# A change to a kernel

A Trainium2 kernel in raw Bass. Each change is traced through the code before it is run; then its result is given, and at the end why.

## The inputs

From the reference program:

~~~python
kernel_name = 'mk_flamingo_gated_d1_seqx_r4_59f8c8'
~~~

The reference program's inputs, by name, type and shape:

~~~text
x: float32 [16, 112, 512]
ctx_1024: float32 [16, 375, 256]
g_xattn: float32 [1]
g_ffn: float32 [1]
L0_xattn_Wq: float32 [512, 512]
L0_xattn_bq: float32 [512]
L0_xattn_Wk: float32 [256, 512]
L0_xattn_bk: float32 [512]
L0_xattn_Wv: float32 [256, 512]
L0_xattn_bv: float32 [512]
L0_xattn_Wkv_dca: float32 [256, 1024]
L0_xattn_bkv_dca: float32 [1024]
L0_xattn_qn_w: float32 [32]
L0_xattn_qn_b: float32 [32]
L0_xattn_kn_w: float32 [32]
L0_xattn_kn_b: float32 [32]
L0_xattn_kn_dca_w: float32 [32]
L0_xattn_kn_dca_b: float32 [32]
L0_xattn_Wo: float32 [512, 512]
L0_xattn_bo: float32 [512]
L0_ffn_Wg: float32 [2, 512]
L0_ffn_W0a: float32 [1024, 512]
L0_ffn_b0a: float32 [1024]
L0_ffn_W0b: float32 [512, 1024]
L0_ffn_b0b: float32 [512]
L0_ffn_W1a: float32 [1024, 512]
L0_ffn_b1a: float32 [1024]
L0_ffn_W1b: float32 [512, 1024]
L0_ffn_b1b: float32 [512]
~~~

## The kernel

This version passes the check below. Parts that the changes do not touch are left out, as marked.

~~~python
from contextlib import ExitStack
import concourse.bass as bass
from concourse import mybir
F32 = mybir.dt.float32
F32R = mybir.dt.float32r
F16 = mybir.dt.float16
ALU = mybir.AluOpType
ACT = mybir.ActivationFunctionType
AX = mybir.AxisListType
P = 128
B, T, C = 16, 112, 512
S, CK, DCA = 375, 256, 16
H, HD = 16, 32
M = S - DCA
SCALE = HD ** -0.5
EPS_HEAD, EPS_ROW = 1e-6, 1e-5
F = 1024
KC, KK, KF = C // P, CK // P, F // P
ROWS = [P, P, M - 2 * P]
KEYS = [P, P, S - 2 * P]
G = 4
NG = H // G
UNIT = 64.0
VW = 66
# ... lines 25 to 33 left out
CHAIN = ["K0", "Q", "K1", "K2"]
class Step:
    def __init__(self, b, parity, parts, base):
        self.b, self.parity, self.base = b, parity, base
        self.a, self.c, self.d, self.e = (x in parts for x in "acde")
# ... lines 39 to 43 left out
    def before(self, use):
        bank = self.bank(use)
        return self.base[bank] + sum(self.bank(u) == bank for u in self.uses[:self.uses.index(use)])
    def after(self):
        return [self.base[k] + sum(self.bank(u) == k for u in self.uses) for k in range(BANKS)]
def at_least(eng, sem, value):
# ... lines 50 to 55 stand in the diff
    st = Step(-1, 1, "ae", st.after())
    body(st)
    st = Step(0, 0, "ace", st.after())
# ... lines 59 to 61 left out
    with eng.Fori(0, PAIRS) as i:
# ... lines 63 to 69 left out
    st = Step(B - 3, 1, "acde", [start[k] + 2 * PAIRS * per[k] for k in range(BANKS)])
    body(st)
    st = Step(B - 2, 0, "acd", st.after())
    body(st)
    st = Step(B - 1, 1, "cd", st.after())
    body(st)
    body(Step(B, 0, "d", st.after()))
class Chain:
    def __init__(self, eng, sem, per_turn=0):
        self.eng, self.sem, self.n, self.base, self.per_turn = eng, sem, 0, 0, per_turn
    def enter(self, i):
        self.before, self.n, self.base = self.n, 0, i * self.per_turn + self.n
# ... lines 82 to 84 left out
    def link(self, ins):
        ins.then_inc(self.sem, 1)
        self.n += 1
        self.eng.wait_ge(self.sem, self.base + self.n)
def one(n, size):
    return slice(n * size, (n + 1) * size) if isinstance(n, int) else bass.ds(n * size, size)
def transfers(n, par, more):
    return n * 8 + (16 * more - 8 * par)
def heads(ap):
    return ap.rearrange("p (h d) -> p h d", d=HD)
def build(nc, a, out):
    x1_dram = nc.dram_tensor("x1_scratch", (B * T, C + 2), F32, kind="Internal").ap()
    vd_dram = nc.dram_tensor("vd_scratch", (B * DCA, H * VW), F32, kind="Internal").ap()
    with ExitStack() as whole:
        def sem(name):
            return whole.enter_context(nc.semaphore(name))
        def sbuf(name, shape, dt=F32):
            return whole.enter_context(nc.sbuf_tensor(name, shape, dt))
# ... lines 103 to 108 stand in the diff
            w = {n: [asb(f"{n}_{part}", [P, k, C], F32R) for part in ("hi", "lo")]
                 for n, k in (("wq", KC), ("wk", KK), ("wv", KK), ("wo", KC))}
# ... lines 111 to 120 stand in the diff
        def sem(name):
            return ctx.enter_context(nc.semaphore(name))
        def bank(name):
            return ctx.enter_context(nc.psum_tensor(name, [P, 512], F32))
        ND = B * DCA // P
        raw = {n: sb(f"raw_{n}", [P, k, C]) for n, k in
               (("wq", KC), ("wk", KK), ("wkd", KK), ("wv", KK), ("wvd", KK), ("wo", KC))}
        bkd, bvd = sb("bkd", [P, C]), sb("bvd", [P, C])
        vd = sb("vd", [P, ND, H, VW])
        kd_w, kd_b = sb("kd_w", [P, HD]), sb("kd_b", [P, HD])
        wd = {n: [sb(f"{n}_{part}", [P, KK, C], F32R) for part in ("hi", "lo")] for n in ("wkd", "wvd")}
        yd = sb("yd", [P, KK, B, DCA])
        yd_hi, yd_lo = sb("yd_hi", [P, KK, B * DCA], F32R), sb("yd_lo", [P, KK, B * DCA], F32R)
        mean = sb("mean", [P, KC * H])
# ... lines 135 to 145 stand in the diff
        centered = sem("prep_centered")
        kd_ready, vd_ready, kd_used, vd_used = (sem(n) for n in ("kd_ready", "vd_ready", "kd_used", "vd_used"))
        added, squared, var_ready, y_ready = (sem(n) for n in ("pre_added", "pre_squared", "pre_var", "pre_y"))
        vd_stored, pooled = sem("vd_stored"), sem("pool_prepared")
        stacked, turned, kept = sem("pre_stacked"), sem("pre_turned"), sem("pre_kept")
        order = ["wkd", "yd", "wvd", "wk", "wv", "wo", "wq"]
        source = {n: raw[n][:, :, :] for n in raw}
        source["yd"] = yd[:, :, :, :].rearrange("p k b d -> p k (b d)")
        target = {**{n: w[n] for n in w}, **{n: wd[n] for n in wd}, "yd": (yd_hi, yd_lo)}
        with nc.Block() as block:
            @block.sync
            def _(sp):
                def load(name, dst, src):
                    sp.dma_start(dst, src).then_inc(loaded[name], 16)
                def wide(name):
                    return a[name].rearrange("(k p) n -> p k n", p=P)
                def spread(ap):
                    return ap.unsqueeze(0).to_broadcast([P, ap.shape[0]])
                load("wkd", raw["wkd"][:, :, :], wide("Wkv_dca")[:, :, 0:C])
                for k in range(KK):
                    load("yd", yd[:, k, :, :], a["ctxT"][:, k * P:(k + 1) * P, M:S].rearrange("b p d -> p b d"))
                load("bkd", bkd[:, :], spread(a["bkv_dca"][0:C]))
                load("wvd", raw["wvd"][:, :, :], wide("Wkv_dca")[:, :, C:2 * C])
                load("kd", kd_w[:, :], spread(a["kn_dca_w"]))
                load("kd", kd_b[:, :], spread(a["kn_dca_b"]))
                load("gates", gate_raw[:, 0:1], spread(a["g_xattn"]))
                load("gates", gate_raw[:, 1:2], spread(a["g_ffn"]))
                load("wk", raw["wk"][:, :, :], wide("Wk_heads"))
                load("wv", raw["wv"][:, :, :], wide("Wv_heads"))
                load("wo", raw["wo"][:, :, :], wide("Wo"))
                load("wq", raw["wq"][:, :, :], wide("Wq"))
                load("rows", rows["bq"][:, :], spread(a["bq"]))
                load("rows", rows["bk"][:, :], spread(a["bk_heads"]))
                load("rows", rows["bv"][:, :], spread(a["bv_heads"]))
                load("rows", bvd[:, :], spread(a["bkv_dca"][C:2 * C]))
# ... lines 181 to 186 stand in the diff
                sp.wait_ge(vd_stored, 16)
            @block.gpsimd
            def _(pool):
                nc.gpsimd.memset(identf[:, :], 0.0).then_inc(idents, 1)
                pool.wait_ge(idents, 1)
                nc.gpsimd.affine_select(out=identf[:, :], in_=identf[:, :], compare_op=ALU.not_equal, fill=1.0,
                                        base=0, pattern=[[-1, P]], channel_multiplier=1).then_inc(idents, 1)
                pool.wait_ge(idents, 2)
                nc.gpsimd.tensor_copy(identh[:, :], identf[:, :]).then_inc(idents, 1)
                pool.wait_ge(loaded["rows"], 16 * (5 + len(norms)))
# ... lines 197 to 202 stand in the diff
                    nc.gpsimd.tensor_tensor(target[name][1][:, :, :], source[name], target[name][0][:, :, :],
                                            ALU.subtract).then_inc(pooled, 1)
            @block.vector
            def _(dve):
                chain = Chain(dve, own)
                link = chain.link
                def center(ap, k):
                    m = mean[:, 0:k * H]
                    link(nc.vector.tensor_reduce(m, ap, AX.X, ALU.add))
                    link(nc.vector.tensor_scalar(m, m, -1.0 / HD, None, ALU.mult))
                    return nc.vector.tensor_tensor(ap, ap, m.unsqueeze(2).to_broadcast([P, k * H, HD]), ALU.add)
                link(nc.vector.memset(stack[:, :, 3 * HD:], 0.0))
                link(nc.vector.memset(stack[:, :, 3 * HD + 1:3 * HD + 4:2], UNIT))
                link(nc.vector.memset(vd[:, :, :, 0:HD + 1], 0.0))
                link(nc.vector.memset(vd[:, :, :, VW - 1:VW], 1.0))
                def center_weight(name):
                    k = KC if name == "wq" else KK
                    dve.wait_ge(loaded[name], 16)
                    center(raw[name][:, :, :].rearrange("p k (h d) -> p (k h) d", d=HD), k).then_inc(centered, 1)
                def low(name):
                    dve.wait_ge(loaded[name], 32 if name == "yd" else 16)
                    dve.wait_ge(hi_ready, order.index(name) + 1)
                    nc.vector.tensor_tensor(target[name][1][:, :, :], source[name], target[name][0][:, :, :],
                                            ALU.subtract).then_inc(lo_ready, 1)
                def take(t):
                    dve.wait_ge(kd_ready, t + 1)
                    nc.vector.tensor_tensor(kb[:, :], pk[:, :], bkd[:, :], ALU.add).then_inc(added, 1)
                    dve.wait_ge(vd_ready, t + 1)
                    nc.vector.tensor_copy(vd[:, t, :, HD + 1:2 * HD + 1], heads(pv[:, :])).then_inc(vd_used, 1)
# ... lines 232 to 236 left out
                def norm(t):
# ... lines 238 to 253 left out
                    nc.vector.tensor_tensor(stack[:, :, 2 * HD:3 * HD], heads(kn[:, :]), stack[:, :, 0:HD],
                                            ALU.subtract).then_inc(stacked, 1)
# ... lines 256 to 264 left out
                dve.wait_ge(loaded["bkd"], 16)
                link(center(heads(bkd[:, :]), 1))
                dve.wait_ge(loaded["kd"], 32)
# ... lines 268 to 274 left out
                dve.wait_ge(loaded["rows"], 16 * (5 + len(norms)))
# ... lines 276 to 283 left out
            def _(act):
                def hi(n):
                    name = order[n]
                    if name in ("wkd", "wk", "wq"):
                        act.wait_ge(centered, 1 + ("wkd", "wk", "wq").index(name))
                    else:
                        act.wait_ge(loaded[name], 32 if name == "yd" else 16)
                    nc.scalar.activation(target[name][0][:, :, :], source[name], ACT.Copy).then_inc(hi_ready, 1)
# ... lines 292 to 303 left out
                act.wait_ge(loaded["gates"], 32)
                nc.scalar.activation(gates[:, :], gate_raw[:, :], ACT.Tanh).then_inc(tanhs, 1)
# ... lines 306 to 315 left out
            def _(pe):
                def product(dst, name, t):
                    pairs = ((yd_hi, 0), (yd_hi, 1), (yd_lo, 0))
                    for n, (k, (y_part, part)) in enumerate((k, p) for k in range(KK) for p in pairs):
                        last = nc.tensor.matmul(dst[:, :], y_part[:, k, t * P:(t + 1) * P],
                                                wd[name][part][:, k, :], start=n == 0, stop=n == 3 * KK - 1)
                    return last
# ... lines 323 to 325 left out
                for t in range(ND):
# ... lines 327 to 329 left out
                    product(pk, "wkd", t).then_inc(kd_ready, 1)
                    product(pv, "wvd", t).then_inc(vd_ready, 1)
                for t in range(ND):
                    pe.wait_ge(stacked, t + 1)
                    for j in range(2):
                        if t:
                            pe.wait_ge(kept, 2 * (t - 1) + j + 1)
# ... lines 337 to 343 stand in the diff
        def sem(name):
            return ctx.enter_context(nc.semaphore(name))
        def bank(name):
# ... lines 347 to 352 left out
        x_hi, x_lo = sb("x_hi", [P, KC, T], F32R), sb("x_lo", [P, KC, T], F32R)
        bn, mv, xve, xln, xy, xr = (sb(n, [T, k]) for n, k in
                                    (("bn", 6), ("mv", 2), ("xve", 1), ("xln", 1), ("xy", 1), ("xr", 1)))
# ... lines 356 to 365 stand in the diff
        p = [[sb(f"p{i}{k}", [P, G * T]) for k in range(3)] for i in range(2)]
        ctxT_raw = sb("ctxT_raw", [VW, H, T])
        inv = sb("inv", [T, G, 2])
        cm, cd = sb("cm", [T, G, HD]), sb("cd", [T, G, HD])
        ctxn = sb("ctxn", [T, H, HD])
# ... lines 371 to 375 left out
        pv = bank("pv_acc")
        w_ready = [sem(f"work_ready{i}") for i in range(BANKS)]
        w_free = [sem(f"work_free{i}") for i in range(BANKS)]
        x_in, y_in, vd_in, x1_out = ([sem(f"{n}{i}") for i in range(2)] for n in ("x_in", "y_in", "vd_in", "x1_out"))
        consts = sem("consts_ready")
        own_v, own_a, own_p = sem("vector_own2"), sem("scalar_own2"), sem("pool_own2")
# ... lines 382 to 385 left out
        s = {n: sem(n) for n in names}
        def wait_free(pe, st, use):
            at_least(pe, w_free[st.bank(use)], st.before(use))
        def wait_ready(eng, st, use):
            eng.wait_ge(w_ready[st.bank(use)], st.before(use) + 1)
        def wait_read(pe, st, use):
            pe.wait_ge(w_free[st.bank(use)], st.before(use) + 1)
        def size_of(tile):
            return T if tile == "Q" else ROWS[int(tile[1])]
# ... lines 395 to 402 left out
        with nc.Block() as block:
            @block.sync
            def _(sp):
                def load(n, par):
                    at_least(sp, s["x_normed"], n - 1)
                    at_least(sp, s["xb_ready"], n - 1)
                    sp.dma_start(x_raw[par][:, :], a["x"].rearrange("b t c -> (b t) c")[one(n, T), :])\
                        .then_inc(x_in[par], 16)
                    at_least(sp, s["y_lo_ready"], n - 1)
                    sp.dma_start(y_raw[par][:, :, :], a["ctxT"].rearrange("b (k p) m -> p (b k) m", p=P)
                                 [:, one(n, KK), :]).then_inc(y_in[par], 16)
                def dca_values(n, par):
                    at_least(sp, s["pv_ready"], NG * (n - 1))
                    sp.dma_start(v_last[par][ROWS[2]:KEYS[2], :, :],
                                 vd_dram[one(n, DCA), :].rearrange("k (h v) -> k h v", h=H)).then_inc(vd_in[par], 16)
                def store(n, par):
                    sp.wait_ge(s["x1_ready"], n + 1)
                    sp.dma_start(x1_dram[one(n, T), :], x1[par][:, :]).then_inc(x1_out[par], 16)
                for par in range(2):
# ... lines 422 to 433 stand in the diff
                        store(i * 2 + par, par)
                        load(b + 3, par)
                        dca_values(b + 2, 1 - par)
# ... lines 437 to 440 left out
                for par in range(2):
                    sp.wait_ge(x1_out[par], 16 * (B // 2) + 1)
            @block.vector
            def _(dve):
# ... lines 445 to 454 stand in the diff
                    link(nv.bn_stats(bn[:, :], x_raw[par][:, :]))
                    nv.memset(xve[:, :], 0.0)
                    link(nv.bn_aggr(mv[:, :], bn[:, :]))
                    nv.tensor_scalar(xve[:, :], mv[:, 1:2], EPS_ROW, None, ALU.add).then_inc(s["x_var"], 1)
                def row_norm(n, par):
                    dve.wait_ge(s["x_rsqrt"], n + 1)
                    link(rstd(nv, link, xr[:, :], xve[:, :], xy[:, :]))
                    nv.tensor_scalar(xn[:, :], x_raw[par][:, :], mv[:, 0:1], xr[:, :], ALU.subtract, ALU.mult)\
                        .then_inc(s["x_normed"], 1)
                def add_bias(st, batch, tile):
                    m, kb = size_of(tile), kbs[CHAIN.index(tile) % 2]
                    at_least(dve, s["scaled"], place(batch, tile) - 1)
                    wait_ready(dve, st, tile)
                    nv.tensor_tensor(kb[0:m, :], work[st.bank(tile)][0:m, :],
                                     rows["bq" if tile == "Q" else "bk"][0:m, :], ALU.add)\
                        .then_inc(w_free[st.bank(tile)], 1)
                def head_var(batch, tile):
                    m, n, r = size_of(tile), place(batch, tile), rs[CHAIN.index(tile) % 2]
# ... lines 473 to 490 left out
                def shifts(b, g):
                    dve.wait_ge(s["top_free"], b * H + G * (g + 1))
# ... lines 493 to 497 left out
                def context(st, use, g):
# ... lines 499 to 503 left out
                    nv.tensor_tensor(cd[:, :, :], ct[:, :, HD + 1:VW - 1], inv[:, :, 1:2].to_broadcast(wide),
                                     ALU.mult).then_inc(w_free[st.bank(use)], 1)
                    link(nv.tensor_tensor(cm[:, :, :], cm[:, :, :], heads(rows["bv"][0:T, :])[:, G * g:G * g + G, :],
                                          ALU.add))
                    dve.wait_ge(w_free[st.bank(use)], st.before(use) + 1)
# ... lines 509 to 516 left out
                def body(st):
# ... lines 518 to 547 left out
                    if st.d:
# ... lines 549 to 552 left out
                        nv.scalar_tensor_tensor(out=x1[npar][:, 0:C], in0=work[st.bank("Wo")][0:T, :],
                                                scalar=gates[0:T, 0:1], in1=xb[npar][:, :],
                                                op0=ALU.mult, op1=ALU.add).then_inc(w_free[st.bank("Wo")], 1)
                    if st.e:
                        low_rows(st, "xT", x_lo, x_hi, s["x_hi_ready"], m + 1)
                    if st.d:
                        dve.wait_ge(w_free[st.bank("Wo")], st.before("Wo") + 1)
# ... lines 560 to 594 left out
            def _(act):
                chain = Chain(act, own_a, SCALAR_OWN)
                link = chain.link
                ns = nc.scalar
                act.preload_act_table_set("natural_log_exp_and_others")
                def square(st, batch, tile):
# ... lines 601 to 603 left out
                    ns.activation(sq[0:m, :], kbs[CHAIN.index(tile) % 2][0:m, :], ACT.Square).then_inc(s["squared"], 1)
                def guess(batch, tile):
# ... lines 606 to 608 left out
                    ns.activation(y[0:m, :], lnv[0:m, :], ACT.Exp, scale=-0.5).then_inc(s["rsqrt_ready"], 1)
                def high(batch, tile):
                    m, n = size_of(tile), place(batch, tile)
                    stack, second = stacks[tile], 2 * HD if tile == "Q" else HD
                    act.wait_ge(s["affine_ready"], n + 1)
                    ns.activation(stack[0:m, :, 0:HD], heads(ka[0:m, :]), ACT.Copy).then_inc(s["high_ready"], 1)
                    ns.activation(stack[0:m, :, second:second + HD], heads(ka[0:m, :]), ACT.Copy)\
                        .then_inc(s["copied_ready"], 1)
                def row_guess(n):
                    act.wait_ge(s["x_var"], n + 1)
                    link(ns.activation(xln[:, :], xve[:, :], ACT.Ln))
                    ns.activation(xy[:, :], xln[:, :], ACT.Exp, scale=-0.5).then_inc(s["x_rsqrt"], 1)
                def context_high(n, par):
                    act.wait_ge(y_in[par], transfers(n, par, 1))
                    ns.activation(y_hi[:, :, :], y_raw[par][:, :, :], ACT.Copy).then_inc(s["y_hi_ready"], 1)
                def copy_pv(b, g):
                    act.wait_ge(s["pv_ready"], b * NG + (g + 1))
                    ns.activation(ctxT_raw[:, G * g:G * g + G, :],
                                  pv[0:VW, 0:G * T].rearrange("v (h t) -> v h t", h=G), ACT.Copy)\
                        .then_inc(s["ctx_copied"], 1)
                def shift_rows(st, use, g):
                    par = st.parity if g else 1 - st.parity
                    wait_ready(act, st, use)
                    ns.activation(qT[par][3 * HD:P, G * g:G * g + G, :],
                                  work[st.bank(use)][3 * HD:P, :].bitcast(F16)[:, 0:G * T]
                                  .rearrange("p (h t) -> p h t", h=G), ACT.Copy).then_inc(w_free[st.bank(use)], 1)
                def exps(b, g):
                    at_least(act, s["pv_ready"], b * NG + (g - 1))
                    for k in range(3):
                        n = b * (3 * NG) + (3 * g + k)
                        act.wait_ge(s["score_ready"], n + 1)
                        ns.activation(p[g % 2][k][0:KEYS[k], :], score[(3 * g + k) % 2][0:KEYS[k], 0:G * T],
                                      ACT.Exp, scale=SCALE).then_inc(s["exp_ready"], 1)
# ... lines 642 to 648 stand in the diff
                    k, j = int(tile[2]), int(tile[3])
                    wait_ready(act, st, tile)
                    ns.activation(kT[1 - st.parity][:, 8 * j:8 * j + 8, k * P:k * P + ROWS[k]],
                                  halves(tile, st, ROWS[k]), ACT.Copy).then_inc(w_free[st.bank(tile)], 1)
                def query_copy(st, j):
                    use = f"qt{j}"
                    wait_ready(act, st, use)
                    ns.activation(qT[1 - st.parity][:, 8 * j:8 * j + 8, :], halves(use, st, T), ACT.Copy)\
                        .then_inc(w_free[st.bank(use)], 1)
                def high_rows(st, use, hi, done):
                    wait_ready(act, st, use)
                    ns.activation(hi[:, :, :].rearrange("p k t -> p (k t)"), work[st.bank(use)][:, 0:KC * T],
                                  ACT.Copy).then_inc(done, 1)
                def body(st):
                    n, npar, m = st.b + 1, 1 - st.parity, st.b + 2
# ... lines 664 to 729 left out
            def _(pool):
# ... lines 731 to 733 left out
                def affine(batch, tile):
                    m, n, k = size_of(tile), place(batch, tile), CHAIN.index(tile) % 2
                    kind = "qn" if tile == "Q" else "kn"
# ... lines 737 to 747 left out
                def low(batch, tile):
                    m, n = size_of(tile), place(batch, tile)
                    pool.wait_ge(s["high_ready"], n + 1)
                    at = HD if tile == "Q" else 2 * HD
                    ng.tensor_tensor(stacks[tile][0:m, :, at:at + HD], heads(ka[0:m, :]),
                                     stacks[tile][0:m, :, 0:HD], ALU.subtract).then_inc(s["low_ready"], 1)
# ... lines 754 to 758 left out
                def body(st):
                    n, npar, m = st.b + 1, 1 - st.parity, st.b + 2
                    if st.a:
                        low(n, "Q")
                        ng.tensor_copy(kT[npar][:, :, M:S],
                                       kdT[:, :, one(n, DCA)]).then_inc(s["kd_copied"], 1)
# ... lines 765 to 767 left out
                    if st.e:
                        context_low(m, st.parity)
# ... lines 770 to 775 left out
                    if st.a:
                        at_least(pool, s["x1_ready"], st.b)
                        pool.wait_ge(x_in[npar], transfers(n, npar, 1))
                        ng.tensor_tensor(xb[npar][:, :], x_raw[npar][:, :], rows["bo"][0:T, :], ALU.add)\
                            .then_inc(s["xb_ready"], 1)
                    if st.e:
# ... lines 782 to 792 stand in the diff
                nt = nc.tensor
                def three(dst, m, left, right, depth, cols):
                    parts = [(k, i, j) for k in range(depth) for i, j in ((0, 0), (0, 1), (1, 0))]
                    for n, (k, i, j) in enumerate(parts):
                        last = nt.matmul(dst, left[i][:, k, cols[0]:cols[0] + m], right[j][:, k, :],
                                         start=n == 0, stop=n == len(parts) - 1)
                    return last
                def turn_rows(st, use, src):
                    wait_free(pe, st, use)
                    for k in range(KC):
                        last = nt.transpose(work[st.bank(use)][:, k * T:(k + 1) * T], src[:, k * P:(k + 1) * P],
                                            identf[0:T, 0:T])
                    last.then_inc(w_ready[st.bank(use)], 1)
                def project(st, tile):
                    k = int(tile[1])
                    wait_free(pe, st, tile)
                    three(work[st.bank(tile)][0:ROWS[k], :], ROWS[k], (y_hi, y_lo), w["w" + tile[0].lower()], KK,
                          (k * P,)).then_inc(w_ready[st.bank(tile)], 1)
                def turn_stack(st, use, batch, tile, j):
# ... lines 812 to 815 left out
                    dst = halves(use, st, m)
                    for h in range(8):
                        last = nt.transpose(dst[:, h, :], stacks[tile][0:m, 8 * j + h, :], identh[0:m, 0:m])
                    last.then_inc(w_ready[st.bank(use)], 1)
# ... lines 820 to 825 left out
                def turn_shift(st, use, batch, g):
                    pe.wait_ge(s["shift_ready"], batch * NG + (g + 1))
                    wait_free(pe, st, use)
                    dst = work[st.bank(use)][3 * HD:P, :].bitcast(F16)
                    for h in range(G):
                        last = nt.transpose(dst[:, h * T:(h + 1) * T], shift[:, G * g + h, :], identh[0:T, 0:T])
                    last.then_inc(w_ready[st.bank(use)], 1)
                def scores(st, g, tiles):
                    for k in tiles:
                        n = st.b * (3 * NG) + (3 * g + k)
                        at_least(pe, s["exp_ready"], n - 1)
                        for h in range(G):
                            last = nt.matmul(score[(3 * g + k) % 2][0:KEYS[k], h * T:(h + 1) * T],
                                             kT[st.parity][:, G * g + h, k * P:k * P + KEYS[k]],
                                             qT[st.parity][:, G * g + h, :], start=True, stop=True)
                        last.then_inc(s["score_ready"], 1)
                def weigh(st, g):
                    pe.wait_ge(s["exp_ready"], st.b * (3 * NG) + 3 * (g + 1))
                    at_least(pe, s["ctx_copied"], st.b * NG + g)
                    if g == 0:
# ... lines 846 to 856 stand in the diff
                    wait_free(pe, st, use)
                    for h in range(G):
                        last = nt.transpose(work[st.bank(use)][0:T, h * VW:(h + 1) * VW],
                                            ctxT_raw[:, G * g + h, :], identf[0:VW, 0:VW])
                    last.then_inc(w_ready[st.bank(use)], 1)
                def body(st):
                    n, npar, m = st.b + 1, 1 - st.parity, st.b + 2
                    if st.c:
                        scores(st, 0, (0, 1))
                        tops(st.b, st.parity, 1, 2, 4)
# ... lines 867 to 920 left out
                    if st.e:
                        assert st.bank("Q") == st.bank("xT")
                        wait_free(pe, st, "Q")
                        pe.wait_ge(s["x_hi_ready"], m + 1)
                        three(work[st.bank("Q")][0:T, :], T, (x_hi, x_lo), w["wq"], KC, (0,))\
                            .then_inc(w_ready[st.bank("Q")], 1)
# ... lines 927 to 950 left out
                    if st.c:
                        weigh(st, 3)
# ... lines 953 to 964 stand in the diff
        def sem(name):
            return ctx.enter_context(nc.semaphore(name))
        def bank(name):
# ... lines 968 to 976 stand in the diff
        x3 = sb("x3_group", [T, G, C])
        x2 = sb("x2", [T, G, C])
        junk = sb("junk", [T, C])
# ... lines 980 to 989 left out
        names = ["w_hi_ready", "w_lo_ready", "pool_hi_ready", "pool_lo_ready", "rows_in", "stats_in", "x1_in", "out_done",
                 "rs_var", "rs_guess", "own_v3", "own_a3", "x2_ready", "biased", "based", "turned",
                 "t_hi_ready", "t_lo_ready", "hidden_ready", "act_ready", "h_ready", "down_ready", "result_free",
# ... lines 993 to 1000 stand in the diff
                return up_w[e][part][:, k, :]
            return down_w[e][part][:, 2 * k:2 * k + 2, :].rearrange("p k n -> p (k n)")
        def wait_split(pe, e, kind, k):
            n = chunks.index((e, kind, k))
            pe.wait_ge(s["w_lo_ready"], min(n + 1, FIRST))
            if n >= FIRST:
# ... lines 1007 to 1023 stand in the diff
                def load_group(g):
                    sp.dma_start(x1[:, :, :], x1_dram.rearrange("(b t) c -> t b c", t=T)[:, one(g, G), :])\
                        .then_inc(s["x1_in"], 16)
                def store_group(g):
                    for t in range(G):
                        sp.wait_ge(s["final"], g * G + (t + 1 + CREDIT["final"]))
                        sp.dma_start(out.rearrange("b t c -> (b t) c")[one(g * G + t, T), :], x3[:, t, :])\
                            .then_inc(s["out_done"], 16)
# ... lines 1032 to 1041 stand in the diff
                with sp.Fori(0, GROUPS - 1) as i:
                    sp.wait_ge(s["result_free"], i * G + G)
                    load_group(i + 1)
                    store_group(i)
                store_group(GROUPS - 1)
                sp.wait_ge(s["out_done"], GROUPS * 16 * G + 1)
            @block.vector
            def _(dve):
# ... lines 1050 to 1054 left out
                def norm_batch(g, t):
# ... lines 1056 to 1059 left out
                    nv.tensor_scalar(x2[:, t, :], row[:, 0:C], row[:, C:C + 1], rg[:, t:t + 1],
                                     ALU.subtract, ALU.mult).then_inc(s["x2_ready"], 1)
                    dve.wait_ge(s["x2_ready"], g * G + (t + 1))
                    link(nv.tensor_tensor_reduce(out=junk[:, :], in0=x2[:, t, :], in1=wg[:, :], scale=1.0,
                                                 scalar=0.0, op0=ALU.mult, op1=ALU.add,
                                                 accum_out=score[:, t:t + 1]))
                    nv.tensor_tensor(row[:, 0:C], row[:, 0:C], b1[:, :], ALU.add).then_inc(s["biased"], 1)
                def add_biases(g):
                    link(nv.tensor_scalar(scale[:, 0, :], score[:, :], 0.0, gates[0:T, 1:2], ALU.is_ge, ALU.mult))
                    link(nv.tensor_scalar(scale[:, 1, :], scale[:, 0, :], -1.0, gates[0:T, 1:2],
                                          ALU.mult, ALU.add))
                    dve.wait_ge(s["biased"], g * G + G)
                    for t in range(G):
                        nv.scalar_tensor_tensor(out=x1[:, t, 0:C], in0=b0[:, :], scalar=scale[:, 0, t:t + 1],
                                                in1=x1[:, t, 0:C], op0=ALU.mult, op1=ALU.add)\
                            .then_inc(s["based"], 1)
                def split_weights(n):
# ... lines 1077 to 1082 stand in the diff
                link(nv.tensor_tensor(rs[:, :], rs_y[:, :], rs_y[:, :], ALU.mult))
# ... lines 1084 to 1093 stand in the diff
                        dve.wait_ge(s["t_hi_ready"], n + 1)
                        nv.tensor_tensor(t_lo[:, :, t * T:(t + 1) * T],
                                         turn[t % 2][:, 0:KC * T].rearrange("p (k t) -> p k t", k=KC),
                                         t_hi[:, :, t * T:(t + 1) * T], ALU.subtract).then_inc(s["t_lo_ready"], 1)
                def split_hidden(g, q):
# ... lines 1099 to 1102 left out
                    nv.tensor_tensor(h_lo[:, q % SLOTS, :], act_out[q % 2][:, :], h_hi[:, q % SLOTS, :],
                                     ALU.subtract).then_inc(s["h_ready"], 1)
                def gather(g, e):
# ... lines 1106 to 1111 left out
                    for t in range(G):
                        nv.scalar_tensor_tensor(out=x3[:, t, :], in0=result[t][0:T, :],
                                                scalar=scale1[:, t:t + 1] if e else scale[:, 0, t:t + 1],
                                                in1=x3[:, t, :] if e else x1[:, t, 0:C],
                                                op0=ALU.mult, op1=ALU.add)\
# ... lines 1117 to 1119 left out
                def group(g, more):
# ... lines 1121 to 1127 left out
                            add_biases(g + 1)
                    if more:
                        low_tokens(g + 1)
# ... lines 1131 to 1138 stand in the diff
                    split_weights(n)
                add_biases(0)
                with dve.Fori(0, GROUPS - 1) as i:
# ... lines 1142 to 1146 left out
            def _(pool):
                for n in range(FIRST, FIRST + RAWS):
                    load_chunk(pool, n)
                for n in range(FIRST, len(chunks)):
                    hi, lo = (chunk(chunks[n], part) for part in range(2))
                    pool.wait_ge(w_in[n], 16)
                    nc.gpsimd.tensor_copy(hi, raw[n % RAWS][:, :]).then_inc(s["pool_hi_ready"], 1)
                    pool.wait_ge(s["pool_hi_ready"], n - FIRST + 1)
                    nc.gpsimd.tensor_tensor(lo, raw[n % RAWS][:, :], hi, ALU.subtract).then_inc(s["pool_lo_ready"], 1)
                    if n + RAWS < len(chunks):
                        load_chunk(pool, n + RAWS)
            @block.scalar
            def _(act):
                ns = nc.scalar
                act.sem_inc(s["act_ready"], CREDIT["act_ready"])
                def high_tokens(g):
                    for t in range(G):
                        act.wait_ge(s["turned"], g * G + (t + 1))
# ... lines 1165 to 1186 stand in the diff
                        act.wait_ge(s["hidden_ready"], n + 1)
                        act.wait_ge(s["h_ready"], n + (CREDIT["h_ready"] - 1))
                        ns.activation(act_out[q % 2][:, :], hidden[q % 2][:, 0:N],
# ... lines 1190 to 1197 left out
            def _(pe):
                nt = nc.tensor
                pe.sem_inc(s["down_ready"], CREDIT["down_ready"])
                def up(g, q):
# ... lines 1202 to 1204 left out
                    if f == 0:
                        wait_split(pe, e, "up", 3)
                    parts = [(k, x, y) for k in range(KC) for x, y in ((0, 0), (0, 1), (1, 0))]
                    for m, (k, x, y) in enumerate(parts):
                        last = nt.matmul(hidden[q % 2][:, 0:N], up_w[e][x][:, k, f * P:(f + 1) * P],
                                         (t_hi, t_lo)[y][:, k, :], start=m == 0, stop=m == len(parts) - 1)
                    last.then_inc(s["hidden_ready"], 1)
                def down(g, q):
                    e, f = q // KF, q % KF
                    pe.wait_ge(s["h_ready"], g * NQ + (q + 1 + CREDIT["h_ready"]))
                    if f % 2 == 0:
                        wait_split(pe, e, "down", f // 2)
# ... lines 1217 to 1221 left out
                    for t in range(G):
                        for x, y in ((0, 0), (0, 1), (1, 0)):
                            last = nt.matmul(result[t][0:T, :], (h_hi, h_lo)[x][:, q % SLOTS, t * T:(t + 1) * T],
                                             down_w[e][y][:, f, :], start=f == 0 and (x, y) == (0, 0),
                                             stop=f == KF - 1 and x == 1)
                    last.then_inc(s["down_ready"], 1)
                def turn_batch(g, t):
# ... lines 1229 to 1231 left out
                    for k in range(KC):
                        last = nt.transpose(turn[t % 2][:, k * T:(k + 1) * T], x2[:, t, k * P:(k + 1) * P],
                                            identf[0:T, 0:T])
                    last.then_inc(s["turned"], 1)
# ... lines 1236 to 1279 left out
~~~

## The check

Each version is built for the chip and then run in the instruction-level simulator with its race detector on. The run must end, and the outputs must be finite and agree with the reference within bounds. A version can fail by a data race, a semaphore race, a deadlock, NaN or inf, wrong values, a read of memory that it has not written, or a refusal by the build. The simulator fills memory that was never written with NaN and refuses most reads of bytes that still belong to an earlier tile.

## Change 1, to the kernel above

~~~diff
--- before.py
+++ after.py
@@ -50,6 +50,7 @@
     if not (isinstance(value, int) and value <= 0):
         eng.wait_ge(sem, value)
 PAIRS = (B - 4) // 2
+RAWS = 3
 def run_steps(eng, body, chain=None):
     st = Step(-2, 0, "e", [0] * BANKS)
     body(st)
@@ -103,6 +104,9 @@
         gates = sbuf("gates", [P, 2])
         identf = sbuf("identf", [P, P])
         identh = sbuf("identh", [P, P], F16)
+        late = {n: sbuf(n, [T, C]) for n in ("wg", "b0", "b1")}
+        raw = [sbuf(f"w_raw{i}", [P, F]) for i in range(RAWS)]
+        first_in = [sem(f"w_in{n}") for n in range(RAWS)]
         with ExitStack() as attention:
             def asb(name, shape, dt=F32):
                 return attention.enter_context(nc.sbuf_tensor(name, shape, dt))
@@ -111,10 +115,10 @@
             rows = {n: asb(f"row_{n}", [P, C]) for n in ("bq", "bk", "bv", "bo")}
             norms = {n: asb(f"row_{n}", [P, HD]) for n in ("qn_w", "qn_b", "kn_w", "kn_b")}
             kdT = asb("kdT", [P, H, B * DCA], F16)
-            prepare(nc, a, w, rows, norms, kdT, vd_dram, gates, identf, identh)
-            attend(nc, a, w, rows, norms, kdT, vd_dram, gates, identf, identh, x1_dram)
-        experts(nc, a, gates, identf, x1_dram, out)
-def prepare(nc, a, w, rows, norms, kdT, vd_dram, gates, identf, identh):
+            prepare(nc, a, w, rows, norms, late, kdT, vd_dram, gates, identf, identh)
+            attend(nc, a, w, rows, norms, kdT, vd_dram, gates, identf, identh, x1_dram, raw, first_in)
+        experts(nc, a, gates, late, identf, x1_dram, raw, first_in, out)
+def prepare(nc, a, w, rows, norms, late, kdT, vd_dram, gates, identf, identh):
     with ExitStack() as ctx:
         def sb(name, shape, dt=F32):
             return ctx.enter_context(nc.sbuf_tensor(name, shape, dt))
@@ -135,11 +139,11 @@
         kb, sq, kn = sb("kb", [P, C]), sb("sq", [P, C]), sb("kn", [P, C])
         ve, lnv, y, r = (sb(n, [P, H]) for n in ("ve", "lnv", "y", "r"))
         stack = sb("stack", [P, H, P], F16)
-        gate_raw = sb("gate_raw", [P, 2])
+        gate_raw, wg1 = sb("gate_raw", [P, 2]), sb("wg1", [T, C])
         pk, pv = bank("pk"), bank("pv")
         pt = [ctx.enter_context(nc.psum_tensor(f"pt{j}", [P, 8, P], F16)) for j in range(2)]
         loaded = {n: sem(f"loaded_{n}") for n in
-                  ("wkd", "yd", "bkd", "wvd", "wk", "wq", "wv", "wo", "kd", "rows", "gates")}
+                  ("wkd", "yd", "bkd", "wvd", "wk", "wq", "wv", "wo", "kd", "rows", "gates", "late")}
         idents, tanhs = sem("idents_ready"), sem("tanhs_ready")
         own, own_act = sem("vector_own"), sem("scalar_own")
         hi_ready, lo_ready = sem("prep_hi_ready"), sem("prep_lo_ready")
@@ -181,6 +185,10 @@
                 load("rows", rows["bo"][:, :], spread(a["bo"]))
                 for n in norms:
                     load("rows", norms[n][:, :], spread(a[n]))
+                load("late", late["wg"][:, :], a["Wg"][0:1, :].to_broadcast([T, C]))
+                load("late", wg1[:, :], a["Wg"][1:2, :].to_broadcast([T, C]))
+                load("late", late["b0"][:, :], a["b0b"].unsqueeze(0).to_broadcast([T, C]))
+                load("late", late["b1"][:, :], a["b1b"].unsqueeze(0).to_broadcast([T, C]))
                 sp.wait_ge(vd_used, ND)
                 sp.dma_start(vd_dram.rearrange("(t p) v -> p t v", p=P),
                              vd[:, :, :, :].rearrange("p t h v -> p t (h v)")).then_inc(vd_stored, 16)
@@ -197,6 +205,13 @@
                 nc.gpsimd.tensor_tensor(rows["bv"][:, :], rows["bv"][:, :], bvd[:, :], ALU.add).then_inc(pooled, 1)
                 pool.wait_ge(tanhs, 1)
                 nc.gpsimd.tensor_tensor(rows["bo"][:, :], rows["bo"][:, :], gates[:, 0:1].to_broadcast([P, C]),
+                                        ALU.mult).then_inc(pooled, 1)
+                pool.wait_ge(loaded["late"], 16 * 4)
+                nc.gpsimd.tensor_tensor(late["wg"][:, :], late["wg"][:, :], wg1[:, :], ALU.subtract).then_inc(pooled, 1)
+                nc.gpsimd.tensor_tensor(late["b0"][:, :], late["b0"][:, :], late["b1"][:, :], ALU.subtract)\
+                    .then_inc(pooled, 1)
+                pool.wait_ge(pooled, 4)
+                nc.gpsimd.tensor_tensor(late["b1"][:, :], late["b1"][:, :], gates[0:T, 1:2].to_broadcast([T, C]),
                                         ALU.mult).then_inc(pooled, 1)
                 for name in ("wv", "wo"):
                     pool.wait_ge(hi_ready, order.index(name) + 1)
@@ -337,7 +352,14 @@
                         for h in range(8):
                             last = nc.tensor.transpose(pt[j][:, h, :], stack[:, 8 * j + h, :], identh[:, :])
                         last.then_inc(turned, 1)
-def attend(nc, a, w, rows, norms, kdT, vd_dram, gates, identf, identh, x1_dram):
+CHUNKS = [(e, kind, k) for e in range(2) for kind in ("up", "down") for k in range(4)]
+def load_raw(eng, a, n, raw, w_in):
+    e, kind, k = CHUNKS[n]
+    src = a[f"W{e}aT"][k * P:(k + 1) * P, :] if kind == "up" else \
+        a[f"W{e}bT"][2 * k * P:2 * (k + 1) * P, :].rearrange("(j p) n -> p j n", p=P)
+    dst = raw[n % RAWS][:, :] if kind == "up" else raw[n % RAWS][:, :].rearrange("p (j n) -> p j n", j=2)
+    eng.dma_start(dst, src).then_inc(w_in[n], 16)
+def attend(nc, a, w, rows, norms, kdT, vd_dram, gates, identf, identh, x1_dram, raw, first_in):
     with ExitStack() as ctx:
         def sb(name, shape, dt=F32):
             return ctx.enter_context(nc.sbuf_tensor(name, shape, dt))
@@ -356,10 +378,12 @@
         kbs, rs = ([sb(f"t_{n}{i}", [P, k]) for i in range(2)] for n, k in (("kb", C), ("r", H)))
         sq, ka = (sb(f"t_{n}", [P, C]) for n in ("sq", "ka"))
         ve, lnv, y = (sb(f"t_{n}", [P, H]) for n in ("ve", "lnv", "y"))
-        stacks = {n: sb(f"stack_{n}", [P, H, P], F16) for n in CHAIN}
+        stack_q, stack_k = (sb(f"stack_{n}", [P, H, P], F16) for n in "qk")
+        stacks = {n: stack_q if n == "Q" else stack_k for n in CHAIN}
         kT = [sb(f"kT{i}", [P, H, S + 1], F16) for i in range(2)]
         qT = [sb(f"qT{i}", [P, H, T], F16) for i in range(2)]
-        v_main = [sb(f"v_main{i}", [P, 2, H, VW]) for i in range(2)]
+        v_first = [sb(f"v_first{i}", [P, H, VW]) for i in range(2)]
+        v_mid = [sb(f"v_mid{i}", [P, H, HD + 1]) for i in range(2)]
         v_last = [sb(f"v_last{i}", [P, H, VW]) for i in range(2)]
         nmax = sb("nmax", [T, G, 2])
         shift = sb("shift", [T, H, HD], F16)
@@ -422,12 +446,14 @@
                     sp.sem_inc(x1_out[par], 1)
                 for n in range(2):
                     load(n, n)
-                sp.wait_ge(consts, 8)
+                sp.wait_ge(consts, 10)
                 for n in range(2):
                     dca_values(n, n)
                 load(2, 0)
                 load(3, 1)
                 dca_values(2, 0)
+                for n in range(RAWS):
+                    load_raw(sp, a, n, raw, first_in)
                 with sp.Fori(0, PAIRS) as i:
                     for par in range(2):
                         b = i * 2 + (1 + par)
@@ -445,10 +471,9 @@
                 chain = Chain(dve, own_v, VECTOR_OWN)
                 link = chain.link
                 nv = nc.vector
-                for n in CHAIN:
-                    link(nv.memset(stacks[n][:, :, 3 * HD:], 0.0))
-                    if n != "Q":
-                        link(nv.memset(stacks[n][:, :, 3 * HD:3 * HD + 3:2], UNIT))
+                link(nv.memset(stack_q[:, :, 3 * HD:], 0.0))
+                link(nv.memset(stack_k[:, :, 3 * HD:], 0.0))
+                link(nv.memset(stack_k[:, :, 3 * HD:3 * HD + 3:2], UNIT))
                 link(nv.memset(shift[:, :, :], 0.0))
                 def row_stats(n, par):
                     dve.wait_ge(x_in[par], transfers(n, par, 1))
@@ -642,7 +667,7 @@
                 def values(st, tile):
                     k, par = int(tile[1]), 1 - st.parity
                     wait_ready(act, st, tile)
-                    dst = v_last[par][0:ROWS[2], :, 0:HD] if k == 2 else v_main[par][:, k, :, 0:HD]
+                    dst = (v_first, v_mid, v_last)[k][par][0:ROWS[k], :, 0:HD]
                     ns.activation(dst, heads(work[st.bank(tile)][0:ROWS[k], :]), ACT.Copy)\
                         .then_inc(w_free[st.bank(tile)], 1)
                 def key_copy(st, tile):
@@ -782,11 +807,12 @@
                         low(m, "K0")
                         affine(m, "Q")
                 for i in range(2):
-                    parts = ((v_main[i][:, :, :, HD:], 0.0), (v_main[i][:, :, :, HD:HD + 1], 1.0),
+                    parts = ((v_first[i][:, :, HD:], 0.0), (v_first[i][:, :, HD:HD + 1], 1.0),
+                             (v_mid[i][:, :, HD:], 1.0),
                              (v_last[i][:, :, HD:], 0.0), (v_last[i][:, :, HD:HD + 1], 1.0))
                     for j, (ap, value) in enumerate(parts):
                         ng.memset(ap, value).then_inc(consts, 1)
-                        pool.wait_ge(consts, 4 * i + j + 1)
+                        pool.wait_ge(consts, 5 * i + j + 1)
                 run_steps(pool, body, chain)
             @block.tensor
             def _(pe):
@@ -846,11 +872,9 @@
                         pe.wait_ge(vd_in[st.parity], transfers(st.b, st.parity, 1))
                     for h in range(G):
                         cols = slice(h * T, (h + 1) * T)
-                        nt.matmul(pv[0:VW, cols], v_last[st.parity][0:KEYS[2], G * g + h, :],
-                                  p[g % 2][2][0:KEYS[2], cols], start=True, stop=False)
-                        for k in range(2):
-                            last = nt.matmul(pv[0:VW, cols], v_main[st.parity][:, k, G * g + h, :],
-                                             p[g % 2][k][:, cols], start=False, stop=k == 1)
+                        for k, (v, width) in enumerate(((v_first, VW), (v_mid, HD + 1), (v_last, VW))):
+                            last = nt.matmul(pv[0:width, cols], v[st.parity][0:KEYS[k], G * g + h, :],
+                                             p[g % 2][k][0:KEYS[k], cols], start=k == 0, stop=k == 2)
                     last.then_inc(s["pv_ready"], 1)
                 def turn_context(st, use, b, g):
                     pe.wait_ge(s["ctx_copied"], b * NG + (g + 1))
@@ -953,12 +977,11 @@
                     if st.a:
                         wait_read(pe, st, "mt0")
                 run_steps(pe, body, None)
-def experts(nc, a, gates, identf, x1_dram, out):
+def experts(nc, a, gates, late, identf, x1_dram, raw, first_in, out):
     N = G * T
     GROUPS = B // G
     SLOTS = 4
     NQ = 2 * KF
-    RAWS = 3
     with ExitStack() as ctx:
         def sb(name, shape, dt=F32):
             return ctx.enter_context(nc.sbuf_tensor(name, shape, dt))
@@ -968,9 +991,7 @@
             return ctx.enter_context(nc.psum_tensor(name, [P, 512], F32))
         up_w = [[sb(f"up{e}_{part}", [P, KC, F], F32R) for part in ("hi", "lo")] for e in range(2)]
         down_w = [[sb(f"down{e}_{part}", [P, KF, C], F32R) for part in ("hi", "lo")] for e in range(2)]
-        raw = [sb(f"w_raw{i}", [P, 1024]) for i in range(RAWS)]
         up_b = sb("up_b", [P, 2, KF])
-        b0, b1, wg = sb("b0", [T, C]), sb("b1", [T, C]), sb("wg", [T, C])
         stats, rs = sb("stats", [T, B, 2]), sb("rs", [T, B])
         rs_ve, rs_ln, rs_y = sb("rs_ve", [T, B]), sb("rs_ln", [T, B]), sb("rs_y", [T, B])
         x1 = sb("x1_group", [T, G, C + 2])
@@ -993,8 +1014,9 @@
                  "final"]
         s = {n: sem(n) for n in names}
         CREDIT = {"h_ready": 2, "act_ready": 2, "t_lo_ready": 2, "down_ready": SLOTS, "final": 1}
-        chunks = [(e, kind, k) for e in range(2) for kind in ("up", "down") for k in range(4)]
-        w_in = [sem(f"w_in{n}") for n in range(len(chunks))]
+        chunks = CHUNKS
+        w_in = first_in + [sem(f"w_in{n}") for n in range(RAWS, len(chunks))]
+        wg, b0, b1 = (late[n] for n in ("wg", "b0", "b1"))
         def chunk(which, part):
             e, kind, k = which
             if kind == "up":
@@ -1007,17 +1029,12 @@
                 pe.wait_ge(s["pool_lo_ready"], n - FIRST + 1)
         FIRST = 7
         def load_chunk(eng, n):
-            e, kind, k = chunks[n]
-            if n >= RAWS:
-                before = n - RAWS
-                if before < FIRST:
-                    eng.wait_ge(s["w_lo_ready"], before + 1)
-                else:
-                    eng.wait_ge(s["pool_lo_ready"], before - FIRST + 1)
-            src = a[f"W{e}aT"][k * P:(k + 1) * P, :] if kind == "up" else \
-                a[f"W{e}bT"][2 * k * P:2 * (k + 1) * P, :].rearrange("(j p) n -> p j n", p=P)
-            dst = raw[n % RAWS][:, :] if kind == "up" else raw[n % RAWS][:, :].rearrange("p (j n) -> p j n", j=2)
-            eng.dma_start(dst, src).then_inc(w_in[n], 16)
+            before = n - RAWS
+            if before < FIRST:
+                eng.wait_ge(s["w_lo_ready"], before + 1)
+            else:
+                eng.wait_ge(s["pool_lo_ready"], before - FIRST + 1)
+            load_raw(eng, a, n, raw, w_in)
         with nc.Block() as block:
             @block.sync
             def _(sp):
@@ -1032,10 +1049,6 @@
                 sp.dma_start(stats[:, :, :], x1_dram.rearrange("(b t) c -> t b c", t=T)[:, :, C:C + 2])\
                     .then_inc(s["stats_in"], 16)
                 sp.sem_inc(s["out_done"], 1)
-                sp.dma_start(b0[:, :], a["b0b"].unsqueeze(0).to_broadcast([T, C])).then_inc(s["rows_in"], 16)
-                sp.dma_start(b1[:, :], a["b1b"].unsqueeze(0).to_broadcast([T, C])).then_inc(s["rows_in"], 16)
-                sp.dma_start(wg[:, :], a["Wg"][0:1, :].to_broadcast([T, C])).then_inc(s["rows_in"], 16)
-                sp.dma_start(junk[:, :], a["Wg"][1:2, :].to_broadcast([T, C])).then_inc(s["rows_in"], 16)
                 load_group(0)
                 for e in range(2):
                     sp.dma_start(up_b[:, e, :], a[f"b{e}a"]).then_inc(s["rows_in"], 16)
@@ -1077,6 +1090,8 @@
                     dve.wait_ge(s["w_hi_ready"], n + 1)
                     nv.tensor_tensor(chunk(chunks[n], 1), raw[n % RAWS][:, :], chunk(chunks[n], 0), ALU.subtract)\
                         .then_inc(s["w_lo_ready"], 1)
+                for n in range(RAWS):
+                    split_weights(n)
                 dve.wait_ge(s["stats_in"], 16)
                 nv.tensor_scalar(rs_ve[:, :], stats[:, :, 1], EPS_ROW, None, ALU.add).then_inc(s["rs_var"], 1)
                 dve.wait_ge(s["rs_guess"], 1)
@@ -1084,10 +1099,6 @@
                 link(nv.tensor_tensor(rs[:, :], rs[:, :], rs_ve[:, :], ALU.mult))
                 link(nv.tensor_scalar(rs[:, :], rs[:, :], -0.5, 1.5, ALU.mult, ALU.add))
                 link(nv.tensor_tensor(rs[:, :], rs[:, :], rs_y[:, :], ALU.mult))
-                dve.wait_ge(s["rows_in"], 16 * 6)
-                link(nv.tensor_tensor(wg[:, :], wg[:, :], junk[:, :], ALU.subtract))
-                link(nv.tensor_tensor(b0[:, :], b0[:, :], b1[:, :], ALU.subtract))
-                link(nv.tensor_scalar(b1[:, :], b1[:, :], gates[0:T, 1:2], None, ALU.mult))
                 def low_tokens(g):
                     for t in range(G):
                         n = g * G + t
@@ -1131,8 +1142,6 @@
                     gather(g, 1)
                 for t in range(G):
                     norm_batch(0, t)
-                    if t:
-                        split_weights(t - 1)
                 split_weights(3)
                 low_tokens(0)
                 for n in range(4, FIRST):
@@ -1165,22 +1174,27 @@
                         ns.activation(t_hi[:, :, t * T:(t + 1) * T],
                                       turn[t % 2][:, 0:KC * T].rearrange("p (k t) -> p k t", k=KC),
                                       ACT.Copy).then_inc(s["t_hi_ready"], 1)
+                def high_weights(n):
+                    act.wait_ge(w_in[n], 16)
+                    ns.activation(chunk(chunks[n], 0), raw[n % RAWS][:, :], ACT.Copy).then_inc(s["w_hi_ready"], 1)
                 for n in range(RAWS):
-                    load_chunk(act, n)
+                    high_weights(n)
                 act.preload_act_table_set("natural_log_exp_and_others")
                 act.wait_ge(s["rs_var"], 1)
                 ns.activation(rs_ln[:, :], rs_ve[:, :], ACT.Ln).then_inc(s["own_a3"], 1)
                 act.wait_ge(s["own_a3"], 1)
                 ns.activation(rs_y[:, :], rs_ln[:, :], ACT.Exp, scale=-0.5).then_inc(s["rs_guess"], 1)
-                act.preload_act_table_set("gelu_and_others")
-                for n in range(FIRST):
+                for n in range(RAWS, 2 * RAWS):
+                    load_chunk(act, n)
+                    if n == RAWS:
+                        act.preload_act_table_set("gelu_and_others")
+                for n in range(RAWS, FIRST):
                     if n == 4:
                         high_tokens(0)
-                    act.wait_ge(w_in[n], 16)
-                    ns.activation(chunk(chunks[n], 0), raw[n % RAWS][:, :], ACT.Copy).then_inc(s["w_hi_ready"], 1)
-                    if n and n + RAWS - 1 < FIRST:
+                    high_weights(n)
+                    if n > RAWS and n + RAWS - 1 < FIRST:
                         load_chunk(act, n + RAWS - 1)
-                act.wait_ge(s["rows_in"], 16 * 6)
+                act.wait_ge(s["rows_in"], 16 * 2)
                 def group(g, more):
                     for q in range(NQ):
                         n = g * NQ + q
~~~

### Trace

1. The hunks, in order.
 - `RAWS = 3` becomes a module constant.
 - `build` gains `late` (wg, b0, b1, each [T, C]), `raw` (3 × [P, F]) and `first_in` (3 semaphores) outside the attention scope. Signatures follow.
 - `prepare` gains `wg1`, semaphore `loaded["late"]`, four loads and three Pool operations on `pooled`.
 - `CHUNKS` and `load_raw` become module level.
 - `attend`: four stacks become `stack_q` and `stack_k`. `v_main` becomes `v_first` and `v_mid`. `consts` goes from 8 to 10. SP issues three raw loads. The `values` destination and the `weigh` matmul order change.
 - `experts`: old buffers and loads go, `rows_in` goes from 6 to 2 transfers, and the weight splits are reordered on DVE and ACT.

2. Late rows. SP issues four loads with `load("late", ...)`, giving 64. Pool waits `16 * 4` on a semaphore of its own, so every part has landed. The rows wait, `16 * (5 + len(norms))`, still counts only rows. `pooled` reads 1 after bv, 2 after bo, 3 after wg and 4 after b0. `pool.wait_ge(pooled, 4)` stands before b1 is overwritten, so the b0 subtraction has finished reading unscaled b1. `gates` is ready through `pool.wait_ge(tanhs, 1)`. The arithmetic equals the removed DVE lines: wg row 0 minus row 1, b0 minus b1, b1 times gate 1. All operands are SBUF, legal for Pool. Any wait on `pooled` in omitted lines cannot be judged.

3. Do the late results reach the experts? They live in `whole`, outside both inner scopes. The last Pool writes cross the same kind of block end as the Pool-written `wo` low part. The removed `dve.wait_ge(s["rows_in"], 16 * 6)` guarded only the moved loads, and `junk` is afterwards written by `tensor_tensor_reduce` as output. The remaining `rows_in` producers are the two `up_b` loads: 32, matching ACT's `16 * 2`.

4. Space. Persistent per-partition bytes: weights 49152, rows 8192, norms 512, kdT 8192, identities and gates 776, late 6144, raw 12288, total 85256. Prepare: raw weights 32768, bkd/bvd 4096, vd 8448, kd rows 256, wd 16384, yd and splits 6144, mean 256, kb/sq/kn 6144, small 256, stack 4096, gate_raw 8, wg1 2048, total 80904. Together that is 166160, under 208 KiB (212992), the usable size the Trainium skill gives in "SBUF — State Buffer". Attend gains 18432 and gives back 8192 (two stacks) and 4224 (v_mid), so +6016. Its printed buffers come to about 94.8 KB, making 180.0 KB; the omitted x, y, x1, xb, xn and context tiles are plausibly near 30 KB, which lands around 210 KB. The total is close and cannot be formed exactly. In experts the buffers only move, so its total does not grow.

5. Values. For k=0, `v_first[par][0:128, :, 0:HD]`; for k=1, `v_mid` likewise; for k=2, rows 0:103 of `v_last`. Constants: v_first columns 33:66 are zero and column 32 is one. `v_mid[:, :, HD:]` is a single column, one. v_last has the old pattern, with rows 103:119 then loaded by DMA. Is every read byte written? v_mid has width 33 = 32 values + 1 constant, so yes. Is the constant ordered before PE? Five memsets per i give 10; SP waits 10 before `dca_values`, and PE waits `vd_in`. Pool's own waits run 1 to 5 and 6 to 10. Closed.

6. Accumulation in `pv`. For each head: first matmul M=66, start=True; second M=33, start=False; third M=66, stop=True. Would the narrow middle one spoil the bits? "PSUM — Partial Sum Buffer" in the Trainium skill says start clears the bank over the written quadrants, here 0 to 2, and every matmul sets bits per quadrant and column. The first sets all three quadrants on these 112 columns. The middle adds on partitions 0:33 and leaves 33:65 alone. The last adds on 0:66. The next head's start clears bits but not data, and the earlier head's group is already complete. Missing products for columns 33:66 of the middle tile were zeros before. Values agree.

7. Shared `stack_k`. K tiles use the same layout: high at 0 and HD, low at 2*HD, constants at 96 and 98. K2 fills only 103 rows, and its transpose reads `[0:m]`. The hazard: ACT `high(K1)` waits only on `affine_ready`, so it could overwrite K0 before `turn_stack` has read it. What orders it would be `key_copy`, whose `wait_ready(act, st, tile)` proves the transpose complete, provided both copies of the earlier tile precede the next `high` on ACT. Pool's `low` is then behind `high_ready`. Pool's printed ends show a rotation: `low(n, "Q")` first, `low(m, "K0")` then `affine(m, "Q")` last, consistent with one tile per phase. K0 to K1 has Q between; K1 to K2 is the tight pair. The ACT and PE bodies are left out, so this place neither closes nor convicts.

8. Raw prefetch in attend. SP writes raw[0..2] with chunks 0 to 2, all "up" and [128, 1024], into memory nobody else uses before the experts. Each has its own semaphore, kept in `whole`. ACT's `act.wait_ge(w_in[n], 16)` in experts uses `first_in` at the same indices, so a transfer outlasting the block is still awaited.

9. Expert start-up. ACT does `high_weights(0..2)`, w_hi = 3. DVE does `split_weights(0..2)`, w_lo = 3, then rs_var; ACT then returns rs_guess. ACT loads 3, 4, 5, waiting w_lo 1, 2, 3: satisfied. `high_weights(3)` makes w_hi 4. DVE norms four batches, splits 3 (w_lo 4), then runs `low_tokens(0)`. ACT at n=4 runs `high_tokens(0)` alongside it, then `high_weights(4)`, then load 6 waiting w_lo 4: satisfied. n=5: 7 < 7 is false, no load. Chunk 6 is loaded once. No cycle.

10. Raw slot reuse. Slot 0 takes chunks 0, 3, 6. Load 3 waits w_lo 1, and DVE's split came after w_hi 1, so both readers are done. Pool load 7 (slot 1) waits w_lo 5, load 8 waits 6, load 9 waits 7, load 10 waits pool_lo 1. Closed.

11. Tables. Copies come before the natural-log preload; "ScalarE: Activation LUTs" in the Trainium skill lists copy as filler in every set. Ln and Exp are issued before the gelu preload, which comes after load 3.

12. Weighing. No printed line yields a fault. The riskiest access is the K1/K2 overwrite of `stack_k`, ordered through `wait_ready` in `key_copy` if the unprinted ACT body has the phase order that Pool's shows; a data race comes second, a tight attend allocation third. The forecast is a pass.

Verdict before the run: it passes the check (chance of passing: 75 in 100).

### Result

The version passed the check.

## Why change 1 passed

A near version deadlocked:

~~~text
DeadlockException: Deadlock detected!
simulate(): machine quiescent with 23 timeline(s) still parked — deadlock:
  core 0 I-5929: parked on SemWait { wait: SyncWait { sync_type: semaphore, id: 180, ant_name: Some("w_hi_ready"), wait_mode: sem_ge_imm, wait_value: Some(4), wait_reg: None }, receive_overhead_ns: 7 }
  core 0 I-6311: parked on SemWait { wait: SyncWait { sync_type: semaphore, id: 181, ant_name: Some("w_lo_ready"), wait_mode: sem_ge_imm, wait_value: Some(5), wait_reg: None }, receive_overhead_ns: 8 }
[cut]
~~~

From that version to this one:

~~~diff
--- before.py
+++ after.py
@@ -1185,5 +1185,5 @@
                 act.wait_ge(s["own_a3"], 1)
                 ns.activation(rs_y[:, :], rs_ln[:, :], ACT.Exp, scale=-0.5).then_inc(s["rs_guess"], 1)
-                for n in range(RAWS, FIRST):
+                for n in range(RAWS, 2 * RAWS):
                     load_chunk(act, n)
                     if n == RAWS:
@@ -1193,4 +1193,6 @@
                         high_tokens(0)
                     high_weights(n)
+                    if n > RAWS and n + RAWS - 1 < FIRST:
+                        load_chunk(act, n + RAWS - 1)
                 act.wait_ge(s["rows_in"], 16 * 2)
                 def group(g, more):
~~~

The start-up of `experts` could most easily have broken. Chunk 6 reuses slot 0, so `load_chunk(act, 6)` first waits for `w_lo_ready` at 4. Only the DVE's `split_weights(3)` supplies that fourth increment, and it waits for `w_hi_ready` at 4, from `high_weights(3)` on ACT.

The near version's `for n in range(RAWS, FIRST)` put load 6 ahead of `high_weights(3)` in ACT's program, which closes a cycle. I-5929, parked on `w_hi_ready` at 4, is likely the DVE's split of chunk 3. I-6311, parked on `w_lo_ready` at 5, is likely Pool's load of chunk 7, a victim. ACT's own wait at 4 is not in the printed part of the message.

The passing version stops early loading at `range(RAWS, 2 * RAWS)`, so loads 3, 4 and 5 need only `w_lo_ready` at 1, 2 and 3, given by the hoisted splits. `if n > RAWS and n + RAWS - 1 < FIRST` then issues load 6 at n=4, behind `high_weights(3)` and `high_weights(4)`. At n=3 it is false, so chunk 5 is not loaded twice; at n=5, 7 < 7 is false. The rule, that an engine must not wait on work needing its own later instruction, comes from the code.

On a chip. No chip run of this version is shown, and a pass in the simulator leaves that open.

The trace in hindsight. The forecast was right. Step 9 decided it: it ran loads 3 to 6 against `w_lo_ready` and found load 6 behind `high_weights(3)`. Step 12 ranked `stack_k` as riskiest instead, without naming load 6.

Step 6 is false in one bound: "leaves 33:65 alone". The middle matmul writes partitions 0:33 of 0:66, so it leaves 33:66 alone. Its conclusion stands.

Step 7 rested on the left-out ACT and PE bodies, and step 4 on a guess near 30 KB for omitted tiles. Step 7 also calls K1 to K2 "the tight pair", but in the order of `CHAIN` K2 is followed directly by the next batch's K0, which shares `stack_k` as well, so there are two such pairs. The pass settles that attend's allocation fits and that the race detector met no conflict on `stack_k` in this run. It does not show the line that orders K1 after K0.

To carry over. When buffer reloads are moved earlier on an engine that also feeds the buffer's consumers, check for each reload that the count it waits for needs no instruction placed later on that same engine.
